# A change to a kernel

A Trainium2 kernel in raw Bass. Each change is traced through the code before it is run; then its result is given, and at the end why.

## The inputs

From the reference program:

~~~python
kernel_name = 'mk_decoder_preln_d1_seqx_r8_5bf762'
~~~

The reference program's inputs, by name, type and shape:

~~~text
x: float32 [32, 128, 128]
ctx_1024: float32 [32, 128, 128]
fside_Bx16xSxS2_0: float32 [32, 16, 128, 128]
fside_SxS2_0: float32 [128, 128]
mask_BxS2_bf0: bool [32, 128]
L0_attn_Wq: float32 [128, 128]
L0_attn_Wk: float32 [128, 128]
L0_attn_Wv: float32 [128, 128]
L0_attn_Wf: float32 [128, 256]
L0_attn_g_norm_w: float32 [32]
L0_attn_Wo: float32 [128, 128]
L0_xattn_Wq: float32 [128, 128]
L0_xattn_bq: float32 [128]
L0_xattn_Wk: float32 [128, 128]
L0_xattn_bk: float32 [128]
L0_xattn_Wv: float32 [128, 128]
L0_xattn_bv: float32 [128]
L0_xattn_Wo: float32 [128, 128]
L0_xattn_bo: float32 [128]
L0_ffn_wi: float32 [512, 128]
L0_ffn_bi: float32 [512]
L0_ffn_wo: float32 [128, 512]
L0_ffn_bo: float32 [128]
L0_ffn_lora_A: float32 [8, 16, 128]
L0_ffn_lora_B: float32 [8, 512, 16]
L0_ffn_gate_w: float32 [8, 128]
L0_ffn_gate_b: float32 [8]
~~~

## The kernel

This version passes the check below. Parts that the changes do not touch are left out, as marked.

~~~python
import concourse.bass as bass
from concourse import mybir
from contextlib import ExitStack
B, T, D = 32, 128, 128
GH, GK, GM = 4, 32, 64
XH, XD = 16, 8
XG = 4
NI = XH // XG
F, E, R = 512, 8, 16
FC = F // 128
PAIRS = B // 2
GROUP = 4
GROUPS = B // GROUP
# ... lines 14 to 16 left out
def need(engine, semaphore, count):
    if isinstance(count, int) and count <= 0:
        return
    engine.wait_ge(semaphore, count)
# ... lines 21 to 29 left out
def decoder(nc, x, ctx_in, fside, amask, kmask, g_wq, g_wk, g_wv, g_wf, g_norm, g_wo,
# ... lines 31 to 35 left out
    with stack:
# ... lines 37 to 78 left out
        woT = sb("woT", [128, FC, 128])
        laT = sb("laT", [128, 128])
        gwT = sb("gwT", [128, E])
        bi_col = sb("bi_col", [128, FC])
        neg_bi = sb("neg_bi", [128, FC])
# ... lines 84 to 87 left out
        before = sb("before", [128, E, E])
        P = sb("c_P", [128, 2, XH, 128])
        spare = P[:].rearrange("p q (n c) t -> p (q n) c t", c=FC)
# ... lines 91 to 93 left out
        NT = GROUP * 128
# ... lines 95 to 112 left out
        banks = stack.enter_context(nc.psum_tensor("banks", [128, 8, 512], fp32))
# ... lines 114 to 130 left out
        out_d = out.rearrange("b t d -> t b d")
        X_PARTS = ((0, 2), (2, 4), (4, 8), (8, 16), (16, 24), (24, 32))
        def bank(i):
            return banks[:, i, :]
        def x_part(sp, i):
            lo, hi = X_PARTS[i]
            sp.dma_start(X[:, lo:hi, :], x_d[:, lo:hi, :]).then_inc(s_x[i], 16)
        def setup_sync(sp):
            x_part(sp, 0)
            for src, lo in ((g_wq, 0), (g_wk, 128), (g_wf, 256)):
                sp.dma_start(g_wqkf[:, lo:lo + src.shape[1]], src).then_inc(s_gw, 16)
            sp.dma_start(g_wv_sb[:], g_wv).then_inc(s_gw, 16)
            x_part(sp, 1)
            sp.dma_start(wi_raw, wi.rearrange("(c p) d -> p c d", p=128)).then_inc(s_fw, 16)
            sp.dma_start(lb_in.rearrange("p c k -> p (c k)").rearrange("p (e n) -> p e n", e=E),
                         lora_b.rearrange("e (p c) r -> p e (c r)", c=FC)).then_inc(s_fw, 16)
            sp.dma_start(wo_raw, wo.rearrange("d (c f) -> d c f", c=FC)).then_inc(s_fw, 16)
            sp.dma_start(la_raw[:], lora_a.rearrange("e r d -> (e r) d")).then_inc(s_fw, 16)
            sp.dma_start(gw_raw[:], gate_w).then_inc(s_fw, 16)
            for c in range(FC):
                sp.dma_start(bi_col[:, c:c + 1], bi[c * 128:(c + 1) * 128, None]).then_inc(s_small, 16)
            sp.dma_start(fbo_row[:], bo[None, :]).then_inc(s_small, 16)
            sp.dma_start(gb_sb[:], gate_b[None, :].broadcast_to([128, E])).then_inc(s_small, 16)
            x_part(sp, 2)
            sp.dma_start(g_wo_raw[:], g_wo).then_inc(s_go, 16)
            for h in range(GH):
                sp.dma_start(g_norm_col[GK * h:GK * h + GK, :], g_norm[:, None]).then_inc(s_go, 16)
            for i in range(3, 6):
                x_part(sp, i)
            sp.dma_start(kmask_sb[:], kmask.rearrange("b s -> (b s)")[None, :].broadcast_to([128, B * 128])).then_inc(s_km, 16)
# ... lines 161 to 167 left out
        GW, GO, XW, FW, SMALL = 16 * 4, 16 * 5, 16 * 9, 16 * 5, 16 * (FC + 2)
# ... lines 169 to 201 left out
        def setup_lora(pool):
            pool.wait_ge(s_fw, FW)
            nc.gpsimd.tensor_copy(lb_raw.rearrange("p c (e r) -> p c e r", r=R),
                                  lb_in.rearrange("p c k -> p (c k)").rearrange("p (e c r) -> p c e r", e=E, c=FC)).then_inc(s_lb, 1)
# ... lines 206 to 218 left out
        def setup_tensor_1(pe):
            pe.wait_ge(s_fw, FW)
            turn_weights((bank(7)[:, 128 * c:128 * c + 128], wi_raw[:, c, :], ident[:]) for c in range(FC))
            turn_weights(((bank(3)[:, 0:128], la_raw[:], ident[:]), (bank(3)[:, 128:128 + E], gw_raw[:], ident[0:E, 0:E])))
            turn_weights((bank(5)[:, 128 * c:128 * c + 128], wo_raw[:, c, :], ident[:]) for c in range(FC))
            pe.wait_ge(s_lb, 1)
            places = bank(4).rearrange("k (p c) -> k c p", c=FC)
            turn_weights((places[:, c, :], lb_raw[:, c, :], ident[:]) for c in range(FC))
        def setup_tensor_2(pe):
# ... lines 228 to 233 left out
            for c in range(FC):
                nc.tensor.matmul(bank(6)[:, 128:256], bi_wide[:, c, :], woT[:, c, :], start=(c == 0), stop=False)
            nc.tensor.matmul(bank(6)[:, 128:256], twos[:], fbo_row[:], start=False, stop=True).then_inc(s_wT, 1)
        def setup_vector_0(dve):
# ... lines 238 to 243 left out
            nc.vector.tensor_copy(bi_wide, bi_col[:, :, None].broadcast_to([128, FC, 128])).then_inc(s_dconst, 1)
# ... lines 245 to 251 left out
        def setup_vector_1(dve):
            dve.wait_ge(s_wT, 4)
            nc.vector.tensor_copy(woT[:].rearrange("p i d -> p (i d)"), bank(5)).then_inc(s_wcopy, 1)
# ... lines 255 to 302 left out
        def inner(ap, n):
            return ap[:, :, None].broadcast_to([128, ap.shape[1], n])
        def gsa_tensor(pe, t, par, gate, turn, intra, mix, finish, ahead, only=None):
# ... lines 306 to 328 left out
            def values():
# ... lines 330 to 383 left out
            def outputs():
# ... lines 385 to 405 left out
            if on(mix, "turned"):
# ... lines 407 to 411 left out
            if on(intra, "logits"):
                slot_logits()
            if on(gate, "inputs"):
                x_turned()
            if on(mix, "mix"):
                slot_mix()
            if on(gate, "gates"):
                queries_keys_gates()
            if on(turn, "values"):
                values()
            if on(mix, "outputs"):
                outputs()
# ... lines 424 to 427 left out
        def gsa_normalise(act, p):
            need(act, G["neg"], p + 1)
            need(act, G["xTp"], p)
            for b in range(2):
                last = nc.scalar.activation(xn[:, b, :], X[:, 2 * p + b, :] if isinstance(p, int) else
                                            X[:, bass.ds(2 * p + b, 1), :].rearrange("p a d -> p (a d)"),
                                            ACT.Identity, bias=neg_mean[:, b:b + 1], scale=rstd[:, b:b + 1])
            last.then_inc(G["xn"], 1)
        def gsa_scalar(act, t, par, gate, turn, intra, mix, finish, ahead, only=None):
# ... lines 437 to 447 left out
            def logs():
                need(act, G["exp1"], t + 1)
                nc.scalar.activation(wk[:], wk[:], ACT.Ln, bias=1.0).then_inc(G["ln"], 1)
# ... lines 451 to 481 left out
            def outputs():
# ... lines 483 to 486 left out
            def root_logs():
# ... lines 488 to 490 left out
                nc.scalar.activation(rt[:], bank(2)[:, 0:256], ACT.Ln, bias=slot_eps[:, 0:1]).then_inc(G["rt"], 1)
            def roots():
# ... lines 493 to 499 left out
            if on(mix, "turned"):
                weights_turned()
            if on(finish, "roots"):
                root_logs()
            if on(turn, "gates"):
                sigmoids()
            if on(finish, "roots"):
                roots()
            if on(gate, "inputs"):
# ... lines 509 to 511 left out
            if on(ahead, "normalise"):
# ... lines 513 to 515 left out
            if on(gate, "gates"):
                absolutes()
            if on(gate, "gates"):
                exps()
            if on(gate, "gates"):
                logs()
            if on(mix, "outputs"):
                outputs()
# ... lines 524 to 533 left out
        def gsa_vector(dve, t, par, gate, turn, intra, mix, finish, ahead, only=None):
# ... lines 535 to 567 left out
            def slot_maxima():
# ... lines 569 to 574 left out
                nc.vector.tensor_tensor(lg[:], lgp, inner(mx[:], GM), ALU.subtract).then_inc(G["shift"], 1)
# ... lines 576 to 591 left out
            def values():
# ... lines 593 to 596 left out
            def add_to_stream():
                p = t - 4
                need(dve, G["y"], p + 1)
                x1 = X[:, bass.ds(2 * p, 2), :]
                nc.vector.tensor_tensor(x1, bank(3)[:, 0:256].rearrange("p (b d) -> p b d", b=2), x1, ALU.add).then_inc(G["x1"], 1)
            def statistics():
# ... lines 603 to 606 left out
            if on(ahead, "statistics"):
                statistics()
            if on(turn, "silu"):
                silu()
            if on(intra, "logits"):
                slot_logits()
            if on(intra, "logits"):
# ... lines 614 to 616 left out
            if on(mix, "mix"):
                causal_mix()
            if on(intra, "sums"):
                slot_sums()
            if on(turn, "values"):
                values()
            if on(intra, "sums"):
                slot_sums_inverted()
            if on(finish, "stream"):
                add_to_stream()
            if on(gate, "gates"):
# ... lines 628 to 640 left out
        def gsa_pool(pool, t, par, gate, turn, intra, mix, finish, ahead, only=None):
# ... lines 642 to 664 left out
            def slot_weights():
# ... lines 666 to 669 left out
                nc.gpsimd.tensor_tensor(slots, slots, inner(ri[:], GM), ALU.mult).then_inc(G["pp"], 1)
# ... lines 671 to 673 left out
            if on(ahead, "roots"):
                roots_ahead()
            if on(finish, "outputs"):
# ... lines 677 to 683 left out
            if on(mix, "squares"):
# ... lines 685 to 687 left out
        def gsa_loop(engine, tick):
            with engine.Fori(6, PAIRS - 2, 2) as t:
# ... lines 690 to 709 left out
        C = {n: sem("c_" + n) for n in (
            "stats", "aggr", "vareps", "rstd", "xn", "Tp", "T", "qkp", "q", "k", "kbd", "cm", "fm",
            "sc", "tt", "ex", "ln", "rc", "pt", "ptD", "ptA", "pv", "oT", "vp", "yp", "v", "x2")}
# ... lines 713 to 718 left out
        def x_tensor(pe, m, q, norm, project, scores, attend, finish, only=None):
            n = 2 * m + q
            o = 1 - q
            def all_scores():
                need(pe, C["q"], n + 2)
                need(pe, C["kbd"], n + 2)
                need(pe, C["tt"], 4 * n + 4)
# ... lines 726 to 741 left out
            def values():
# ... lines 743 to 745 left out
            def outputs():
# ... lines 747 to 771 left out
            if on(scores, "scores"):
                all_scores()
            if on(attend, "turned0"):
                weights_turned(0)
            if on(project, "inputs"):
                inputs_turned()
            if on(attend, "turned1"):
                weights_turned(1)
            if on(finish, "mix"):
# ... lines 781 to 783 left out
            if on(attend, "turned2"):
                weights_turned(2)
            if on(attend, "turned3"):
                weights_turned(3)
            if on(scores, "values"):
                values()
            if on(finish, "outputs"):
                outputs()
        def x_scalar(act, m, q, norm, project, scores, attend, finish, only=None):
            n = 2 * m + q
            o = 1 - q
            def exps(batch, par, i):
                need(act, C["tt"], 4 * batch + i + 1)
                for h in range(XG * i, XG * i + XG):
                    last = nc.scalar.activation(P[:, par, h, :], P[:, par, h, :], ACT.Exp, bias=mn[:, par, h:h + 1], scale=-1.0)
# ... lines 799 to 803 left out
            def queries():
                need(act, C["qkp"], n + 3)
                need(act, C["sc"], 4 * n + 4)
                nc.scalar.activation(qx[:, q, :], bank(0)[:, 0:128], ACT.Identity, bias=bq_col[:],
                                     scale=0.5 * float(XD) ** -0.5).then_inc(C["q"], 1)
            def keys():
                need(act, C["qkp"], n + 3)
                need(act, C["kbd"], n + 2)
                nc.scalar.activation(kx[:], bank(0)[:, 128:256], ACT.Identity, bias=bk_col[:]).then_inc(C["k"], 1)
# ... lines 813 to 825 left out
            if on(attend, "exps1"):
                exps(n, q, 1)
            if on(attend, "exps2"):
                exps(n, q, 2)
            if on(project, "inputs"):
                inputs_turned()
            if on(attend, "exps3"):
                exps(n, q, 3)
            if on(scores, "exps0"):
                exps(n + 1, o, 0)
            if on(finish, "sums"):
# ... lines 837 to 839 left out
            if on(finish, "sums"):
# ... lines 841 to 843 left out
            if on(attend, "turned3"):
                weights_turned()
        def x_row(m, q, k):
            n = 2 * m + q + k
            return X[:, n, :] if isinstance(n, int) else X[:, bass.ds(n, 1), :].rearrange("p a d -> p (a d)")
        def x_vector(dve, m, q, norm, project, scores, attend, finish, only=None):
            n = 2 * m + q
            o = 1 - q
            def score(i):
# ... lines 853 to 860 left out
                last.then_inc(C["tt"], 1)
            def statistics():
# ... lines 863 to 869 left out
            def normalise():
# ... lines 871 to 874 left out
            def masks():
                need(dve, C["fm"], n + 3)
                km = kmask_sb[:, bass.ds((n + 3) * T, T)]
                nc.vector.scalar_tensor_tensor(cm[:], km, -3.0e38, half_mask[:], ALU.mult, ALU.add).then_inc(C["cm"], 1)
            def outputs():
# ... lines 880 to 890 left out
            def values():
# ... lines 892 to 896 left out
            if on(norm, "statistics"):
                statistics()
            if on(scores, "scores0"):
                score(0)
            if on(attend, "turned0"):
                weights_turned(0)
            if on(scores, "scores1"):
                score(1)
            if on(attend, "turned1"):
                weights_turned(1)
            if on(scores, "scores2"):
# ... lines 908 to 910 left out
            if on(scores, "scores3"):
                score(3)
            if on(finish, "outputs"):
                outputs()
            if on(attend, "turned2"):
                weights_turned(2)
            if on(finish, "stream"):
                add_to_stream()
            if on(scores, "values"):
                values()
            if on(norm, "normalise"):
                normalise()
            if on(norm, "masks"):
                masks()
        def x_pool(pool, m, q, norm, project, scores, attend, finish, only=None):
            n = 2 * m + q
            def roots():
# ... lines 928 to 933 left out
            def biases():
                need(pool, C["cm"], n + 3)
                need(pool, s_fs[q], 32 * (m + 2))
                need(pool, C["tt"], 4 * n + 4)
                nc.gpsimd.tensor_tensor(fm[:, q, :, :], fs[:, q, :, :], bc(cm[:], XH), ALU.add).then_inc(C["fm"], 1)
            def keys_apart():
                need(pool, C["k"], n + 3)
                need(pool, C["sc"], 4 * n + 4)
                nc.gpsimd.tensor_tensor(kbd[:, q, :, :], bc(kx[:], XG), inner(k_mask[:], 128), ALU.mult).then_inc(C["kbd"], 1)
            on = named(only)
            if on(project, "biases"):
                biases()
            if on(project, "keys"):
                keys_apart()
            if on(norm, "roots"):
                roots()
        def x_peeled(step, n, *only):
            step(n // 2, n % 2, *(0 <= n + k < B for k in (3, 2, 1, 0, -1)), only or None)
        def x_loop(engine, step):
            for n in range(4, B - 4):
                x_peeled(step, n)
        def x_loads(sp):
            def load(m, q):
                n = 2 * m + q
                need(sp, C["Tp"], n - 1)
                sp.dma_start(ctxb[:, q, :], ctx_in[bass.ds(n, 1)].rearrange("o s d -> (o s) d")).then_inc(s_ctx[q], 16)
                need(sp, C["fm"], n - 1)
                bias = fside[bass.ds(n, 1)].rearrange("o h t s -> (o t) h s")
                for half in range(2):
                    rows = slice(64 * half, 64 * half + 64)
                    sp.dma_start(fs[rows, q, :, :], bias[rows, :, :]).then_inc(s_fs[q], 16)
            load(0, 0)
            load(0, 1)
            with sp.Fori(1, B // 2, 1) as m:
                load(m, 0)
                load(m, 1)
        at[0] = 0
        xn3 = carve([128, GROUP, 128])
        xT3 = carve([128, 2, NT])
        uT = carve([128, NT])
        lgt = carve([128, GROUP, E])
        rmx = carve([128, GROUP])
        ex = carve([128, GROUP, E])
        beats = carve([128, GROUP, E, E])
        ties = carve([128, GROUP, E, E])
        rank = carve([128, GROUP * E])
        top = carve([128, GROUP * E])
        den = carve([128, GROUP])
        rden = carve([128, GROUP])
        num = carve([128, GROUP])
        vs = carve([128, 2, GROUP])
        hot = carve([128, 2, GROUP, E * R])
        r1 = carve([128, FC, NT])
        hT = carve([128, FC, NT])
        us = carve([128, 2, NT]).bitcast(fp32r)
        y3 = carve([128, 2, GROUP, 128])
        gated_bias = carve([128, GROUP, 128])
        assert at[0] <= late
        M = {n: sem("f_" + n) for n in (
            "stats", "aggr", "vareps", "rstd", "xn", "Tp", "xT", "lg", "up", "uT", "l0", "mx", "sh", "ex", "fl", "gt", "eq",
            "eq2", "sum", "rank", "top", "et", "num", "den", "rden", "vs", "hot1", "hot", "hp", "um", "i1", "r1", "i2", "h",
            "y", "out", "bias", "added",
            "x_high", "x_low", "u_high", "u_low")}
        s_out = [sem(f"stored{i}") for i in range(2)]
        def f_tensor(pe, m, q, norm, route, expert, only=None):
            t = 2 * m + q
            def x_turned():
                need(pe, M["xn"], t + 1)
                need(pe, M["uT"], t)
                for b in range(GROUP):
                    last = nc.tensor.transpose(bank(1)[:, 128 * b:128 * b + 128], xn3[:, b, :], ident[:])
                last.then_inc(M["Tp"], 1)
            def logits():
                need(pe, M["xT"], t + 1)
                need(pe, M["l0"], t)
                for b in range(GROUP):
                    last = nc.tensor.matmul(bank(4)[:, E * b:E * b + E], xT3[:, q, 128 * b:128 * b + 128], gwT[:],
                                            start=True, stop=True)
                last.then_inc(M["lg"], 1)
            def lora_inner():
                need(pe, M["xT"], t + 1)
                nc.tensor.matmul(bank(1), laT[:], xT3[:, q, :], start=True, stop=True).then_inc(M["up"], 1)
            def choices_turned():
                need(pe, M["hot"], t + 1)
                need(pe, M["um"], t)
                for w in range(2):
                    for b in range(GROUP):
                        last = nc.tensor.transpose(bank(5 + w)[:, 128 * b:128 * b + 128], hot[:, w, b, :], ident[:])
                last.then_inc(M["hp"], 1)
            def product(out, weight, moving, start, stop, **also):
                for k, (a, b) in enumerate(PASSES):
                    last = nc.tensor.matmul(out, weight[:, a, :], moving[:, b, :], start=start and k == 0,
                                            stop=stop and k == len(PASSES) - 1, **also)
                return last
            p, o = t - 1, 1 - q
            def first(c):
                need(pe, M["x_low"], p + 1)
                need(pe, M["h"], FC * p + c - 1)
                product(bank(2 + c % 2), wi_s[:, :, 128 * c:128 * c + 128], xs[:, o, :, :], True, False)
                need(pe, M["um"], p + 1)
                product(bank(2 + c % 2), lb_s[:, :, 128 * c:128 * c + 128], um[:, o, 0, :, :], False, True).then_inc(M["i1"], 1)
            def second(c):
# ... lines 1036 to 1041 stand in the diff
                for b in range(GROUP):
                    for c in range(FC):
# ... lines 1044 to 1049 stand in the diff
            if on(expert, "first"):
                first(0)
            if on(route, "logits"):
                logits()
            if on(expert, "experts"):
                second(0)
                first(1)
            if on(route, "logits"):
                lora_inner()
            if on(expert, "experts"):
                second(1)
                first(2)
                first(3)
                second(2)
                second(3)
            if on(route, "choices"):
                choices_turned()
            if on(expert, "down"):
                down()
        def f_scalar(act, m, q, norm, route, expert, only=None):
            t = 2 * m + q
            p = t - 1
            def relu(c):
                need(act, M["i1"], FC * p + c + 1)
                need(act, M["h"], FC * (p - 1) + c + 1)
                nc.scalar.activation(r1[:, c, :], bank(2 + c % 2), ACT.Relu, bias=bi_col[:, c:c + 1]).then_inc(M["r1"], 1)
            def x_turned():
                need(act, M["Tp"], t + 1)
                need(act, M["x_low"], t - 1)
                nc.scalar.copy(xT3[:, q, :], bank(1)).then_inc(M["xT"], 1)
            def x_high():
                need(act, M["xT"], t + 1)
                need(act, M["i1"], FC * (t - 1))
                nc.scalar.copy(xs[:, q, HIGH, :], xT3[:, q, :]).then_inc(M["x_high"], 1)
            def lora_inner():
                need(act, M["up"], t + 1)
                need(act, M["u_low"], t)
                nc.scalar.copy(uT[:], bank(1)).then_inc(M["uT"], 1)
                need(act, M["uT"], t + 1)
                need(act, M["um"], t)
                nc.scalar.copy(us[:, HIGH, :], uT[:]).then_inc(M["u_high"], 1)
            def gate_exps():
                need(act, M["sh"], t + 1)
                need(act, M["den"], t)
                nc.scalar.activation(ex[:], lgt[:], ACT.Exp).then_inc(M["ex"], 1)
            on = named(only)
            if on(route, "inputs"):
                x_turned()
            if on(expert, "first"):
                relu(0)
            if on(route, "logits"):
                gate_exps()
            if on(expert, "experts"):
                relu(1)
            if on(route, "logits"):
                lora_inner()
                x_high()
            if on(expert, "experts"):
                relu(2)
                relu(3)
        def f_vector(dve, m, q, norm, route, expert, only=None):
            t = 2 * m + q
            p, o = t - 1, 1 - q
            def x3(k):
                g = t + k
                return X[:, GROUP * g:GROUP * g + GROUP, :] if isinstance(g, int) else X[:, bass.ds(GROUP * g, GROUP), :]
# ... lines 1116 to 1118 left out
            def statistics():
# ... lines 1120 to 1127 left out
            def normalise():
# ... lines 1129 to 1132 left out
                    last = nc.vector.tensor_scalar(xn3[:, b, :], src[:, b, :], meanvar[:, b, 0:1], rstd[:, b:b + 1],
                                                   ALU.subtract, ALU.mult)
                last.then_inc(M["xn"], 1)
            def logits():
                need(dve, M["lg"], t + 1)
                step(nc.vector.tensor_tensor(lgt[:], bank(4)[:, 0:GROUP * E].rearrange("p (b e) -> p b e", e=E),
                                             bc(gb_sb[:], GROUP), ALU.add), "l0")
                step(nc.vector.tensor_reduce(rmx[:], lgt[:], AX.X, ALU.max), "mx")
                step(nc.vector.tensor_tensor(lgt[:], lgt[:], inner(rmx[:], E), ALU.subtract), "sh")
            def ranks():
                need(dve, M["ex"], t + 1)
                step(nc.vector.tensor_scalar(lgt[:], lgt[:], EXP_FLOOR, None, ALU.max), "fl")
                other = lgt[:, :, None, :].broadcast_to([128, GROUP, E, E])
                own = lgt[:, :, :, None].broadcast_to([128, GROUP, E, E])
                nc.vector.tensor_tensor(beats[:], other, own, ALU.is_gt).then_inc(M["gt"], 1)
                step(nc.vector.tensor_tensor(ties[:], other, own, ALU.is_equal), "eq")
                flat = before[:].rearrange("p e j -> p (e j)")[:, None, :].broadcast_to([128, GROUP, E * E])
                tf = ties[:].rearrange("p b e j -> p b (e j)")
                step(nc.vector.tensor_tensor(tf, tf, flat, ALU.mult), "eq2")
                need(dve, M["gt"], t + 1)
                step(nc.vector.tensor_tensor(beats[:], beats[:], ties[:], ALU.add), "sum")
                step(nc.vector.tensor_reduce(rank[:], beats[:].rearrange("p b e j -> p (b e) j"), AX.X, ALU.add), "rank")
            def choices():
                need(dve, M["rank"], t + 1)
                need(dve, M["hp"], t)
                wide = inner(rank[:], R)
                h0 = hot[:, 0, :, :].rearrange("p b (e r) -> p (b e) r", r=R)
                h1 = hot[:, 1, :, :].rearrange("p b (e r) -> p (b e) r", r=R)
                step(nc.vector.tensor_scalar(h0, wide, 0.0, None, ALU.is_equal), "hot1")
                nc.vector.scalar_tensor_tensor(h1, wide, 1.0, h0, ALU.is_equal, ALU.subtract).then_inc(M["hot"], 1)
            def gates():
                step(nc.vector.tensor_scalar(top[:], rank[:], 2.0, None, ALU.is_lt), "top")
                step(nc.vector.tensor_tensor(top[:], top[:], ex[:].rearrange("p b e -> p (b e)"), ALU.mult), "et")
                nc.vector.tensor_reduce(num[:], top[:].rearrange("p (b e) -> p b e", e=E), AX.X, ALU.add).then_inc(M["num"], 1)
                step(nc.vector.tensor_reduce(den[:], ex[:], AX.X, ALU.add), "den")
                step(nc.vector.reciprocal(rden[:], den[:]), "rden")
                need(dve, M["num"], t + 1)
                need(dve, M["out"], t - 1)
                need(dve, M["bias"], t - 1)
                nc.vector.tensor_tensor(vs[:, q, :], num[:], rden[:], ALU.mult).then_inc(M["vs"], 1)
            def chosen_inner():
                need(dve, M["hp"], t + 1)
                need(dve, M["u_low"], t + 1)
                need(dve, M["i2"], FC * (t - 1))
                for w in range(2):
                    for part in (HIGH, LOW):
                        last = nc.vector.tensor_tensor(um[:, q, w, part, :], bank(5 + w), us[:, part, :], ALU.mult)
                last.then_inc(M["um"], 1)
            def hidden(c):
                need(dve, M["i2"], FC * p + c + 1)
                need(dve, M["y"], p)
                nc.vector.scalar_tensor_tensor(hT[:, c, :], bank(2 + c % 2), neg_bi[:, c:c + 1], r1[:, c, :],
                                               ALU.max, ALU.add).then_inc(M["h"], 1)
            def add_to_stream():
                old = x3(-1)
                need(dve, M["y"], p + 1)
# ... lines 1189 to 1197 stand in the diff
            if on(route, "logits"):
                logits()
            if on(expert, "experts"):
                hidden(0)
            if on(route, "ranks"):
                ranks()
            if on(expert, "experts"):
                hidden(1)
            if on(route, "choices"):
                choices()
            if on(route, "gates"):
                gates()
            if on(expert, "experts"):
                hidden(2)
                hidden(3)
            if on(route, "inner"):
                chosen_inner()
            if on(norm, "normalise"):
                normalise()
            if on(expert, "experts"):
                add_to_stream()
        def f_pool(pool, m, q, norm, route, expert, only=None):
            t = 2 * m + q
            def roots():
                need(pool, M["aggr"], GROUP * (t + 2))
                need(pool, M["rstd"], t + 1)
                nc.gpsimd.tensor_tensor(vareps[:], meanvar[:, :, 1], eps_tile[:, 0:GROUP], ALU.add).then_inc(M["vareps"], 1)
                need(pool, M["vareps"], t + 2)
                need(pool, M["xn"], t + 1)
                nc.gpsimd.tensor_tensor(rstd[:], vareps[:], minus_half[:, 0:GROUP], ALU.pow).then_inc(M["rstd"], 1)
            def x_low():
                need(pool, M["x_high"], t + 1)
                nc.gpsimd.tensor_tensor(xs[:, q, LOW, :], xT3[:, q, :], xs[:, q, HIGH, :], ALU.subtract).then_inc(M["x_low"], 1)
            def u_low():
                need(pool, M["u_high"], t + 1)
                nc.gpsimd.tensor_tensor(us[:, LOW, :], uT[:], us[:, HIGH, :], ALU.subtract).then_inc(M["u_low"], 1)
            def output_bias():
                need(pool, M["vs"], t + 1)
                need(pool, M["added"], t)
                nc.gpsimd.tensor_tensor(gated_bias[:], bc(f_bias[:], GROUP), inner(vs[:, q, :], 128), ALU.mult).then_inc(M["bias"], 1)
                need(pool, M["bias"], t + 1)
                x3 = X[:, bass.ds(GROUP * t, GROUP), :]
                nc.gpsimd.tensor_tensor(x3, x3, gated_bias[:], ALU.add).then_inc(M["added"], 1)
            on = named(only)
            if on(route, "inputs"):
                x_low()
            if on(norm, "roots"):
                roots()
            if on(route, "inner"):
                u_low()
            if on(route, "bias"):
                output_bias()
        def f_peeled(tick, t, *names):
            tick(t // 2, t % 2, *(0 <= t + k < GROUPS for k in (1, 0, -1)), names or None)
        def f_loop(engine, tick):
            with engine.Fori(1, GROUPS // 2 - 1, 1) as m:
                tick(m, 0, True, True, True)
                tick(m, 1, True, True, True)
# ... lines 1256 to 1268 stand in the diff
            setup_sync(sp)
            x_loads(sp)
            f_stores(sp)
        @blk.gpsimd
        def _(pool):
            gsa = lambda *a: gsa_pool(pool, *a)
            cross = lambda *a: x_pool(pool, *a)
            experts = lambda *a: f_pool(pool, *a)
            setup_identity(pool)
            gsa_rstd(pool, 0)
            setup_slot_masks(pool)
            gsa_peeled(gsa, 0)
            setup_lora(pool)
            setup_constants(pool)
            for t in range(1, 6):
                gsa_peeled(gsa, t)
            gsa_loop(pool, gsa)
            for t in range(PAIRS - 2, PAIRS):
                gsa_peeled(gsa, t)
            pool.wait_ge(G["xn"], PAIRS)
            x_peeled(cross, -3)
            gsa_peeled(gsa, PAIRS)
            pool.wait_ge(s_xw, XW)
            pool.wait_ge(s_wcopy, 6)
            pool.wait_ge(s_dconst, 5)
            x_peeled(cross, -2)
            gsa_peeled(gsa, PAIRS + 1, "outputs")
            gsa_peeled(gsa, PAIRS + 1, "weights")
            x_peeled(cross, -1)
            gsa_peeled(gsa, PAIRS + 1, "squares")
            x_peeled(cross, 0)
            gsa_peeled(gsa, PAIRS + 2, "outputs", "squares")
            x_peeled(cross, 1)
            gsa_peeled(gsa, PAIRS + 3)
            for n in range(2, 4):
                x_peeled(cross, n)
            x_loop(pool, cross)
            for n in range(B - 4, B - 2):
                x_peeled(cross, n)
# ... lines 1308 to 1318 stand in the diff
                f_peeled(experts, t)
        @blk.scalar
        def _(act):
            gsa = lambda *a: gsa_scalar(act, *a)
            cross = lambda *a: x_scalar(act, *a)
            experts = lambda *a: f_scalar(act, *a)
            setup_loads(act)
            nc.scalar.preload_act_table_set("natural_log_exp_and_others")
            gsa_normalise(act, 0)
            for t in range(0, 2):
                gsa_peeled(gsa, t)
            act.wait_ge(s_const, 1)
            for t in range(2, 6):
                gsa_peeled(gsa, t)
            gsa_loop(act, gsa)
            for t in range(PAIRS - 2, PAIRS + 1):
                gsa_peeled(gsa, t)
            act.wait_ge(s_dconst, 5)
            act.wait_ge(s_xw, XW)
            gsa_peeled(gsa, PAIRS + 1, "turned", "roots")
            x_peeled(cross, -2)
            gsa_peeled(gsa, PAIRS + 1, "exps")
            x_peeled(cross, -1, "inputs", "keys", "queries")
            gsa_peeled(gsa, PAIRS + 2, "turned")
            gsa_peeled(gsa, PAIRS + 1, "outputs")
            x_peeled(cross, -1, "exps0")
            x_peeled(cross, 0, "exps1", "exps2")
            gsa_peeled(gsa, PAIRS + 2, "outputs")
            x_peeled(cross, 0, "exps3", "inputs", "keys", "queries", "exps0", "turned3")
            gsa_peeled(gsa, PAIRS + 2, "roots")
            x_peeled(cross, 1)
            gsa_peeled(gsa, PAIRS + 3)
            for n in range(2, 4):
                x_peeled(cross, n)
            x_loop(act, cross)
            for n in range(B - 4, B - 2):
                x_peeled(cross, n)
# ... lines 1356 to 1371 stand in the diff
        @blk.vector
        def _(dve):
            gsa = lambda *a: gsa_vector(dve, *a)
            cross = lambda *a: x_vector(dve, *a)
            experts = lambda *a: f_vector(dve, *a)
            dve.wait_ge(s_x[0], 16)
            gsa_stats(dve, 0)
            dve.wait_ge(s_x[1], 16)
            gsa(0, 0, False, False, False, False, False, True)
            setup_vector_0(dve)
            gsa(0, 0, True, False, False, False, False, False)
            dve.wait_ge(s_masks, 1)
            dve.wait_ge(s_x[2], 16)
            gsa(1, 1, False, True, False, False, False, True)
            setup_vector_1(dve)
            gsa(1, 1, True, False, False, False, False, False)
            setup_vector_2(dve)
            gsa_peeled(gsa, 2)
            dve.wait_ge(s_x[3], 16)
            gsa_peeled(gsa, 3)
            dve.wait_ge(s_x[4], 16)
            dve.wait_ge(s_x[5], 16)
            for t in range(4, 6):
                gsa_peeled(gsa, t)
            gsa_loop(dve, gsa)
            for t in range(PAIRS - 2, PAIRS):
                gsa_peeled(gsa, t)
            dve.wait_ge(G["xn"], PAIRS)
            dve.wait_ge(G["x1"], 2)
            x_peeled(cross, -3, "statistics", "aggregates")
            gsa_peeled(gsa, PAIRS)
            dve.wait_ge(s_km, 16)
            x_peeled(cross, -3, "normalise", "masks")
            gsa_peeled(gsa, PAIRS + 1, "attention")
            x_peeled(cross, -2, "statistics", "aggregates")
            gsa_peeled(gsa, PAIRS + 1, "logits")
            x_peeled(cross, -2, "normalise", "masks")
            gsa_peeled(gsa, PAIRS + 1, "sums")
            gsa_peeled(gsa, PAIRS + 1, "mix")
            x_peeled(cross, -1, "statistics", "aggregates", "scores0", "scores1", "scores2", "scores3")
            gsa_peeled(gsa, PAIRS + 2, "mix")
            gsa_peeled(gsa, PAIRS + 1, "stream")
            x_peeled(cross, -1, "values", "normalise", "masks")
            x_peeled(cross, 0)
            x_peeled(cross, 1)
            gsa_peeled(gsa, PAIRS + 2, "stream")
            x_peeled(cross, 2)
            gsa_peeled(gsa, PAIRS + 3)
            dve.wait_ge(G["x1"], PAIRS)
            x_peeled(cross, 3)
            x_loop(dve, cross)
            for n in range(B - 4, B - 2):
# ... lines 1424 to 1446 stand in the diff
        @blk.tensor
        def _(pe):
            gsa = lambda *a: gsa_tensor(pe, *a)
            cross = lambda *a: x_tensor(pe, *a)
            experts = lambda *a: f_tensor(pe, *a)
            pe.wait_ge(s_ident, 1)
            pe.wait_ge(s_gw, GW)
            gsa_peeled(gsa, 0)
            setup_tensor_0(pe)
            setup_tensor_1(pe)
            pe.wait_ge(s_masks, 1)
            pe.wait_ge(s_wcopy, 3)
            gsa_peeled(gsa, 1)
            setup_tensor_2(pe)
            pe.wait_ge(s_wcopy, 5)
            pe.wait_ge(s_dconst, 5)
            gsa_peeled(gsa, 2)
            pe.wait_ge(s_wcopy, 6)
            for t in range(3, 6):
                gsa_peeled(gsa, t)
            gsa_loop(pe, gsa)
            for t in range(PAIRS - 2, PAIRS + 1):
                gsa_peeled(gsa, t)
            gsa_peeled(gsa, PAIRS + 1, "attention", "turned", "squares")
            pe.wait_ge(G["silu"], PAIRS)
            x_peeled(cross, -2)
            gsa_peeled(gsa, PAIRS + 1, "logits", "mix")
            pe.wait_ge(G["shift"], PAIRS)
            pe.wait_ge(G["rt"], PAIRS - 2)
            x_peeled(cross, -1, "scores", "inputs", "queries")
            gsa_peeled(gsa, PAIRS + 2, "turned")
            gsa_peeled(gsa, PAIRS + 1, "outputs")
            x_peeled(cross, -1, "values")
            gsa_peeled(gsa, PAIRS + 2, "mix")
            gsa_peeled(gsa, PAIRS + 1, "project")
            gsa_peeled(gsa, PAIRS + 2, "outputs")
            pe.wait_ge(G["un"], PAIRS)
            x_peeled(cross, 0, "scores", "inputs", "turned0")
            pe.wait_ge(G["x1"], PAIRS - 2)
            x_peeled(cross, 0, "turned1", "queries", "turned2", "turned3", "values")
            pe.wait_ge(C["ptD"], 3)
            gsa_peeled(gsa, PAIRS + 2, "squares")
            x_peeled(cross, 1, "scores")
            pe.wait_ge(G["rt"], PAIRS - 1)
            x_peeled(cross, 1, "turned0", "inputs", "turned1", "mix", "queries", "turned2", "turned3", "values", "outputs")
            pe.wait_ge(C["ptD"], 6)
            gsa_peeled(gsa, PAIRS + 3, "squares")
            pe.wait_ge(C["ptA"], 2)
            gsa_peeled(gsa, PAIRS + 2, "project")
            x_peeled(cross, 2, "scores")
            pe.wait_ge(G["rt"], PAIRS)
            x_peeled(cross, 2, "turned0", "inputs")
            pe.wait_ge(G["x1"], PAIRS - 1)
            x_peeled(cross, 2, "turned1", "mix", "queries", "turned2", "turned3", "values", "outputs")
            pe.wait_ge(C["ptA"], 3)
            gsa_peeled(gsa, PAIRS + 3, "project")
            x_peeled(cross, 3, "scores", "turned0", "inputs")
            pe.wait_ge(G["x1"], PAIRS)
            x_peeled(cross, 3, "turned1", "mix", "queries", "turned2", "turned3", "values", "outputs")
# ... lines 1506 to 1529 stand in the diff
_INS = ['x', 'ctx_1024', 'fside_Bx16xSxS2_0', 'fside_SxS2_0', 'mask_BxS2_bf0', 'L0_attn_Wq', 'L0_attn_Wk', 'L0_attn_Wv',
        'L0_attn_Wf', 'L0_attn_g_norm_w', 'L0_attn_Wo', 'L0_xattn_Wq', 'L0_xattn_bq', 'L0_xattn_Wk', 'L0_xattn_bk',
        'L0_xattn_Wv', 'L0_xattn_bv', 'L0_xattn_Wo', 'L0_xattn_bo', 'L0_ffn_wi', 'L0_ffn_bi', 'L0_ffn_wo', 'L0_ffn_bo',
        'L0_ffn_lora_A', 'L0_ffn_lora_B', 'L0_ffn_gate_w', 'L0_ffn_gate_b']
def kernel(**inputs):
    import numpy as _np
    import concourse.bacc as _bacc
    from concourse import mybir as _mybir
    from concourse.bass_utils import run_bass_kernel_spmd as _run
    nc = _bacc.Bacc("TRN2", target_bir_lowering=False, num_devices=1)
    arrays, args = {}, []
    for name in _INS:
        a = _np.ascontiguousarray(inputs[name])
        arrays[f"in_{name}_dram"] = a
        args.append(nc.dram_tensor(f"in_{name}_dram", a.shape, _mybir.dt.from_np(a.dtype), kind="ExternalInput").ap())
    out = nc.dram_tensor("out_dram", (B, T, D), _mybir.dt.float32, kind="ExternalOutput").ap()
    decoder(nc, *args, out)
    r = _run(nc, [arrays], core_ids=[0])
    return r.results[0]["out_dram"]
~~~

## The check

Each version is built for the chip and then run in the instruction-level simulator with its race detector on. The run must end, and the outputs must be finite and agree with the reference within bounds. A version can fail by a data race, a semaphore race, a deadlock, NaN or inf, wrong values, a read of memory that it has not written, or a refusal by the build. The simulator fills memory that was never written with NaN and refuses most reads of bytes that still belong to an earlier tile.

## Change 1, to the kernel above

~~~diff
--- before.py
+++ after.py
@@ -1036,6 +1036,14 @@
                 need(pe, M["r1"], FC * p + c + 1)
                 product(bank(2 + c % 2), lb_s[:, :, 128 * c:128 * c + 128], um[:, o, 1, :, :], False, True,
                         skip_group_check=True).then_inc(M["i2"], 1)
+            def down_part(c):
+                need(pe, M["h"], FC * p + c + 1)
+                need(pe, M["out"], p)
+                for b in range(GROUP):
+                    last = nc.tensor.matmul(bank(7)[:, 128 * b:128 * b + 128], hT[:, c, 128 * b:128 * b + 128],
+                                            woT[:, c, :], start=(c == 0), stop=(c == FC - 1), skip_group_check=True)
+                    if c == FC - 1:
+                        last.then_inc(M["y"], 1)
             def down():
                 need(pe, M["h"], FC * p + FC)
                 need(pe, M["out"], p)
@@ -1044,6 +1052,19 @@
                         last = nc.tensor.matmul(bank(7)[:, 128 * b:128 * b + 128], hT[:, c, 128 * b:128 * b + 128],
                                                 woT[:, c, :], start=(c == 0), stop=(c == FC - 1))
                 last.then_inc(M["y"], 1)
+            if expert and not route:
+                first(0)
+                first(1)
+                second(0)
+                second(1)
+                first(2)
+                first(3)
+                down_part(0)
+                second(2)
+                second(3)
+                for c in range(1, FC):
+                    down_part(c)
+                return
             on = named(only)
             if on(route, "inputs"):
                 x_turned()
@@ -1189,9 +1210,14 @@
                 need(dve, M["added"], p + 1)
                 need(dve, s_out[o], 16 * (m + q))
                 for b in range(GROUP):
+                    if not route:
+                        need(dve, M["y"], p + 1 + b)
                     last = nc.vector.scalar_tensor_tensor(y3[:, o, b, :], bank(7)[:, 128 * b:128 * b + 128], vs[:, o, b:b + 1],
                                                           old[:, b, :], ALU.mult, ALU.add)
-                last.then_inc(M["out"], 1)
+                    if not route:
+                        last.then_inc(M["out"], 1)
+                if route:
+                    last.then_inc(M["out"], 1)
             on = named(only)
             if on(norm, "statistics"):
                 statistics()
@@ -1256,13 +1282,14 @@
         def f_stores(sp):
             for q in range(2):
                 sp.sem_inc(s_out[q], 16)
-            with sp.Fori(0, GROUPS // 2, 1) as m:
-                for q in range(2):
-                    g = 2 * m + q
-                    sp.wait_ge(M["out"], g + 1)
-                    sp.dma_start(out_d[:, bass.ds(GROUP * g, GROUP), :], y3[:, q, :, :]).then_inc(s_out[q], 16)
-            for q in range(2):
-                sp.wait_ge(s_out[q], 16 * (GROUPS // 2 + 1))
+            for g in range(GROUPS - 1):
+                sp.wait_ge(M["out"], g + 1)
+                sp.dma_start(out_d[:, GROUP * g:GROUP * g + GROUP, :], y3[:, g % 2, :, :]).then_inc(s_out[g % 2], 16)
+            for b in range(GROUP):
+                sp.wait_ge(M["out"], GROUPS + b)
+                sp.dma_start(out_d[:, GROUP * (GROUPS - 1) + b, :], y3[:, 1, b, :]).then_inc(s_out[1], 16)
+            sp.wait_ge(s_out[0], 16 * (GROUPS // 2 + 1))
+            sp.wait_ge(s_out[1], 16 * (GROUPS // 2 + GROUP))
         blk = stack.enter_context(nc.Block())
         @blk.sync
         def _(sp):
@@ -1308,11 +1335,8 @@
             pool.wait_ge(C["xn"], B)
             f_peeled(experts, -1)
             x_peeled(cross, B - 2)
-            pool.wait_ge(M["hot"], 1)
-            f_peeled(experts, 0, "inner")
-            f_peeled(experts, 0, "roots")
-            f_peeled(experts, 0, "inputs")
-            f_peeled(experts, 0, "bias")
+            f_peeled(experts, 0)
+            x_peeled(cross, B)
             f_peeled(experts, 1)
             f_loop(pool, experts)
             for t in range(GROUPS - 2, GROUPS + 1):
@@ -1356,16 +1380,13 @@
             act.wait_ge(s_small, SMALL)
             act.wait_ge(G["x1"], PAIRS)
             f_peeled(experts, -1)
-            x_peeled(cross, B - 2, "exps1", "exps2", "exps3", "exps0", "sums")
+            x_peeled(cross, B - 2)
+            f_peeled(experts, 0, "inputs")
             x_peeled(cross, B - 1, "exps1")
-            x_peeled(cross, B - 2, "turned3")
-            f_peeled(experts, 0, "inputs")
-            x_peeled(cross, B - 1, "exps2")
             f_peeled(experts, 0, "logits")
-            x_peeled(cross, B - 1, "exps3", "sums", "turned3")
+            x_peeled(cross, B - 1, "exps2", "exps3", "sums", "turned3")
             x_peeled(cross, B)
-            f_peeled(experts, 1, "first")
-            f_peeled(experts, 1, "inputs", "logits", "experts")
+            f_peeled(experts, 1)
             f_loop(act, experts)
             for t in range(GROUPS - 2, GROUPS + 1):
                 f_peeled(experts, t)
@@ -1424,23 +1445,17 @@
                 x_peeled(cross, n)
             dve.wait_ge(C["xn"], B)
             dve.wait_ge(C["x2"], 2 * GROUP)
-            f_peeled(experts, -1, "statistics")
-            x_peeled(cross, B - 2, "scores0", "turned0", "scores1", "turned1")
-            f_peeled(experts, -1, "normalise")
-            x_peeled(cross, B - 2, "scores2", "scores3", "outputs", "turned2", "values")
-            f_peeled(experts, 0, "logits")
-            x_peeled(cross, B - 2, "stream")
+            f_peeled(experts, -1)
+            x_peeled(cross, B - 2)
+            f_peeled(experts, 0, "statistics")
             x_peeled(cross, B - 1, "turned0")
-            f_peeled(experts, 0, "ranks", "choices")
+            f_peeled(experts, 0, "logits", "ranks", "choices")
             x_peeled(cross, B - 1, "turned1", "outputs", "turned2", "stream")
-            f_peeled(experts, 0, "statistics")
-            f_peeled(experts, 0, "inner", "normalise")
-            x_peeled(cross, B, "outputs")
-            f_peeled(experts, 0, "gates")
-            f_peeled(experts, 1, "statistics")
-            x_peeled(cross, B, "stream")
+            f_peeled(experts, 0, "normalise")
+            f_peeled(experts, 0, "gates", "inner")
+            x_peeled(cross, B)
             dve.wait_ge(C["x2"], B)
-            f_peeled(experts, 1, "logits", "experts", "ranks", "choices", "gates", "inner", "normalise")
+            f_peeled(experts, 1)
             f_loop(dve, experts)
             for t in range(GROUPS - 2, GROUPS + 1):
                 f_peeled(experts, t)
@@ -1506,24 +1521,17 @@
             x_loop(pe, cross)
             for n in range(B - 4, B - 2):
                 x_peeled(cross, n)
-            x_peeled(cross, B - 2, "scores", "turned0", "turned1", "mix", "turned2", "turned3", "values")
-            pe.wait_ge(C["tt"], 4 * B - 2)
+            f_peeled(experts, -1)
+            x_peeled(cross, B - 2)
+            pe.wait_ge(C["tt"], 4 * B)
             f_peeled(experts, 0, "inputs")
             x_peeled(cross, B - 1, "turned0")
-            x_peeled(cross, B - 2, "outputs")
             f_peeled(experts, 0, "logits")
-            x_peeled(cross, B - 1, "turned1", "mix", "turned2")
-            pe.wait_ge(C["tt"], 4 * B)
+            x_peeled(cross, B - 1, "turned1", "mix", "turned2", "turned3", "outputs")
             f_peeled(experts, 0, "choices")
-            x_peeled(cross, B - 1, "outputs")
-            x_peeled(cross, B - 1, "turned3")
-            x_peeled(cross, B, "mix")
-            f_peeled(experts, 1, "first")
-            f_peeled(experts, 1, "inputs")
-            x_peeled(cross, B, "outputs")
-            f_peeled(experts, 1, "logits", "experts", "choices")
+            x_peeled(cross, B)
             pe.wait_ge(C["x2"], B)
-            f_peeled(experts, 1, "down")
+            f_peeled(experts, 1)
             f_loop(pe, experts)
             for t in range(GROUPS - 2, GROUPS + 1):
                 f_peeled(experts, t)
~~~

### Trace

1. Hunks in order.
 - f_tensor gains `down_part(c)`: bank 7, `hT`, `woT`, semaphores `h`, `out`, `y`.
 - f_tensor gains an early branch `if expert and not route:` that orders first, second and down_part, then returns: banks 2, 3, 7.
 - f_vector `add_to_stream`: per-`b` wait on `y` and per-`b` increment of `out` when `route` is false; `y3`, bank 7.
 - f_stores: Fori replaced by static stores, the last group split in four; `s_out`, `y3`, `out_d`.
 - Pool head: one `f_peeled(experts, 0)`, and the wait on `hot` removed.
 - Scalar, vector and tensor heads: coarser interleave of x steps 30, 31, 32 with f steps -1, 0, 1; the tensor wait on `C["tt"]` changes.

2. When is the new branch taken? GROUPS = 32/4 = 8. `f_peeled` gives norm, route, expert as `0 <= t + k < GROUPS` for k = 1, 0, -1. At t = 8 this is False, False, True. At t = -1 expert is False, and at t = 0..7 route is True. The branch runs only at t = 8, with m = 4, q = 0, p = 7, o = 1, and no names, so the return skips nothing else that is due.

3. Store counts. `out` rises by 1 for p = 0..6, reaching 7, then by 4 at p = 7, reaching 11. The static loop waits 1..7 for g = 0..6. The tail waits `GROUPS + b` = 8, 9, 10, 11, so each piece has its own increment. `s_out[0]` gets 16 + 4*16 = 80, and the wait is 16*5 = 80. `s_out[1]` gets 16 + 3*16 + 4*16 = 128, and the wait is 16*(4+4) = 128. Both close.

4. Can the four last DMAs confuse a wait on `s_out[1]`? The vector wait at p = 7 is `16 * (m + q)` = 64, reached by the initial 16 and stores 1, 3, 5. The last four are issued only after `out` reaches 8, which follows that wait. The only later wait is the full 128. No ambiguous count remains. The destination `out_d[:, 28 + b, :]` and source `y3[:, 1, b, :]` are both [128, 128].

5. Order of first and second at t = 8. `first(c)` waits on `h >= FC*p + c - 1`, so first(2) needs 28 + 1 = 29, hidden(0) done, which needs second(0), issued earlier. first(3) needs 30, hidden(1), from second(1), also earlier. down_part(0) needs `h >= 29`. second(2) waits on `r1`, which relu(2) raises after `i1` from first(2). The increments of `i1` run c = 0, 1, 2, 3 and those of `i2` likewise. Vector runs hidden 0..3 in order, and scalar relu 0..3. No cycle is seen in the printed lines.

6. Accumulation in bank 7. The old `down` has b outside and c inside: each 128-column group opens, adds and closes before the next opens. The new `down_part(c)` runs all four b for one c, with `start=(c == 0)`, so four groups are open at once in one bank. Does a later start disturb an earlier group? `bank(7)` is `banks[:, 7, :]`, 512 fp32, exactly 2 KiB, and each output covers all 128 partitions, hence all four quadrants. The Trainium skill (PSUM page) states that a `first_mm` matmul clears the written bits over the whole 2 KiB bank on the quadrants it writes, whichever columns it writes, and that the next non-first matmul of a group so cleared overwrites its partial sum.

7. By hand, bits per 128-column block.
 - c = 0, b = 0: all cleared, block 0 set.
 - c = 0, b = 1: all cleared, block 1 set.
 - c = 0, b = 2: only block 2 set.
 - c = 0, b = 3: only block 3 set.
 - c = 1, b = 0: `start=False`, bit clear, so block 0 is overwritten and the c = 0 product is lost. The same holds for b = 1 and b = 2. For b = 3 the bit is set, and it adds.
 - c = 2, 3: all bits set, all add.
 Blocks 0, 1, 2 end as the sum over c = 1, 2, 3; only block 3 is whole. Nothing re-adds c = 0. `skip_group_check=True`, by its name, removes a check on groups and changes no bits.

8. Effect: rows 28, 29, 30 of the batch lose a quarter of the 512 hidden terms of the down projection. These values are finite: the overwritten data is a product, not unwritten memory. vs scales the result before it is added to the stream, so the error is of the order of a part of the FFN output.

9. The release per block. Matmul c = 3, b = 0 raises `y` to 8; vector waits `p + 1 + b` = 8 and reads bank 7 columns 0..127 while tensor still has b = 1, 2, 3 to write in bank 7. Is that ordered? `y >= 8` orders only block 0. The byte ranges are disjoint, so no byte race exists, but the PSUM page says that different columns of one bank and quadrant still collide between engines. On the chip this is a second fault. Whether the simulator's detector reports disjoint columns is not settled by the printed lines.

10. Does this branch of `y` upset other waits? `hidden` waits `y >= p` = 7, met by p = 6. `y` ends at 11, and nothing later counts it. `down_part` needs `out >= 7`, so bank 7 was read before its reuse.

11. Heads. Pool now runs x_low, roots, u_low, bias for t = 0 in code order. roots waits on `aggr >= 8` and `xn >= 1`; vector issues `f_peeled(experts, 0, "statistics")` before x step 31, so `aggr` does not depend on u_low. u_low waits on `u_high` from scalar "logits", and vector "inner" comes after. The removed wait on `hot` has no data role in u_low, which reads `uT` and `us`.

12. Tensor head: the wait `C["tt"] >= 4 * B` = 128 follows x step 30, whose scores for n + 1 = 31 vector finishes in its own step 30. f "inputs" then waits on `xn >= 1`, issued by vector in step -1. "choices" waits on `hot`, which vector issues after x "turned0" of step 31 and before "turned1". Tensor has issued "turned0" and "logits" by then. Scalar runs "inputs" for f 0 before "exps1" of step 31; it waits on `Tp`, behind "tt". No cycle appears; the bodies of weights_turned and both x outputs are left out.

13. Weighing. The lost c = 0 product in bank 7 follows on every schedule from the written bits, so it ranks first as a value error. The bank overlap in step 9 is next, and would show earlier if the detector works by bank. The forecast is a run that ends with finite outputs wrong in batch rows 28 to 30.

Verdict before the run: it gives wrong values (chance of passing: 17 in 100).

### Result

The version failed with a data race.

~~~text
PsumBankConflict: PSUM bank conflict (core 0): DVE READ(banks) and the earlier PE WRITE(banks) both use PSUM bank 7, partitions 0-31, and nothing orders them: the earlier instruction is PE instruction #3233 and engine DVE is only synchronized with PE instructions through #3230.
Prior Instruction I-10038 :  PE Matmult out=[dt.float32@banks_set+3968:[[4096, 128], [1, 128]]] in=[dt.float32@woT_set+384:[[512, 128], [1, 128]], dt.float32@shared_set+7704:[[18432, 128], [1, 128]]] start_tensor_calc=False stop_tensor_calc=True tile_size=(128, 128) tile_position=(0, 0)  update:S[f_y]++1
Current Instruction I-6046 : DVE TensorScalarPtr wait:S[f_y]>=8 out=[dt.float32@shared_set+9368:[[18432, 128], [1, 128]]] in=[dt.float32@banks_set+3584:[[4096, 128], [1, 128]], dt.float32@shared_set+2708:[[18432, 128], [1, 1]], dt.float32@X_set+3584:[[4096, 128], [1, 128]]] op0=AluOpType.mult reverse0=False op1=AluOpType.add reverse1=False apply_transpose=False is_tensor_scalar_addr=False is_scalar_tensor_tensor=True is_tensor_tensor_scan=False negate_second_output=False  update:S[f_out]++1
~~~

## Trying a fix

Step 9 found this: DVE I-6046 waits `y >= 8`, which covers PE #3230, and reads offset 3584, while #3233 writes 3968, also in bank 7. A repair must give each `b` its own bank, which also cures the lost products of steps 6 and 7.

~~~diff
--- before.py
+++ after.py
@@ -1038,8 +1038,10 @@
                         skip_group_check=True).then_inc(M["i2"], 1)
             def down_part(c):
+                need(pe, M["l0"], t)
+                need(pe, M["um"], t)
                 need(pe, M["h"], FC * p + c + 1)
                 need(pe, M["out"], p)
                 for b in range(GROUP):
-                    last = nc.tensor.matmul(bank(7)[:, 128 * b:128 * b + 128], hT[:, c, 128 * b:128 * b + 128],
+                    last = nc.tensor.matmul(bank(4 + b)[:, 0:128], hT[:, c, 128 * b:128 * b + 128],
                                             woT[:, c, :], start=(c == 0), stop=(c == FC - 1), skip_group_check=True)
                     if c == FC - 1:
@@ -1213,5 +1215,6 @@
                     if not route:
                         need(dve, M["y"], p + 1 + b)
-                    last = nc.vector.scalar_tensor_tensor(y3[:, o, b, :], bank(7)[:, 128 * b:128 * b + 128], vs[:, o, b:b + 1],
+                    product = bank(7)[:, 128 * b:128 * b + 128] if route else bank(4 + b)[:, 0:128]
+                    last = nc.vector.scalar_tensor_tensor(y3[:, o, b, :], product, vs[:, o, b:b + 1],
                                                           old[:, b, :], ALU.mult, ALU.add)
                     if not route:
~~~

At t = 8 the four groups occupy banks 4 to 7, so each start clears only its own bank and each `y` count releases a bank that PE has finished. Banks 4, 5 and 6 have no routing work left: `l0` and `um` both reach 8 from t = 0..7, and `out >= 7` frees bank 7. The new waits should close. The remaining risk is a fault in the split stores or in the values, which the halt may have hidden. Chance of passing: 90 in 100.

The patched version passed the check.

The run confirms that the four tail groups in banks 4 to 7 pass the check and agree with the reference; the patched version was not run on a chip. The patch cures the fault and keeps the release per block. "A repair must give each `b` its own bank" is too strong: waiting for all four blocks would also order the pair, but would give up that release and would leave the lost c = 0 products to be mended separately. That `l0` reaches 8 rests on the left-out `step`. `skip_group_check=True` remains, and no run tested it or the new waits alone.

## Why change 1 failed

The rule is on the PSUM page of the Trainium skill: two engines may not touch one bank and quadrant at once, even in disjoint columns. Before the change, the single `y` increment after all the matmuls of `down` ordered every block before the first read.

A chip can be harmed when the two accesses overlap in time: the page reports `PSUM_COLLISION` with wrong reads. The lost c = 0 products are a separate fault by the same page, and the failing run stopped before any comparison.

The trace in hindsight. Step 9 found the pair exactly, then closed with "Whether the simulator's detector reports disjoint columns is not settled by the printed lines." That left open the point on which the result turned. The check runs with its race detector on, and the PSUM page says to guard by bank × quadrant, not by address, so the overlap was to be weighed as a race. The phrase "no byte race exists" was therefore beside the point.

Step 13 then ranked the lost c = 0 product first. That product would show only in the final comparison, while a detector stops at the access, during the same tail, so the forecast of a run that ends was false. The absence of ordering between the b = 0 read and the b = 1, 2, 3 writes was already visible in the increments and needed no lucky timing.

Steps 6 to 8 stand by the skill page, though no run compared the values of the failing version; the patched version, which passed, has one group in each bank. The counts in steps 3, 5 and 10 hold.

To carry over. When a change splits one completion increment so that a reader starts on part of a PSUM bank, check that the engine still writing has no later write in the same bank and quadrant that is left unordered against the read; disjoint columns do not help. Rank such a conflict ahead of value errors that only the final comparison can show.
